# A change to a kernel

A Trainium2 kernel in raw Bass. Each change is traced through the code before it is run; then its result is given, and at the end why.

## The inputs

From the reference program:

~~~python
kernel_name = 'mk_seq_preln_d1_jaxref_r8_678c91'
~~~

The reference program's inputs, by name, type and shape:

~~~text
L0_attn_x: float32 [4, 512, 128]
L0_attn_wq: float32 [128, 128]
L0_attn_w_down: float32 [128, 64]
L0_attn_wk_up: float32 [64, 128]
L0_attn_wv_up: float32 [64, 128]
L0_attn_wo: float32 [128, 128]
L0_ffn_gate_w: float32 [8, 128]
L0_ffn_expert_bias: float32 [8]
L0_ffn_w1: float32 [8, 128, 352]
L0_ffn_w2: float32 [8, 352, 128]
L0_ffn_w3: float32 [8, 128, 352]
~~~

## The kernel

This version passes the check below. Parts that the changes do not touch are left out, as marked.

~~~python
from contextlib import ExitStack
import numpy as np
import concourse.bass as bass
from concourse import mybir
F32 = mybir.dt.float32
BF16 = mybir.dt.bfloat16
U32 = mybir.dt.uint32
I32 = mybir.dt.int32
ALU = mybir.AluOpType
ACT = mybir.ActivationFunctionType
AXX = mybir.AxisListType.X
P = 128
NB, T, E = 4, 512, 128
H = 16
D = E // H
L = E // 2
PAGE = 32
NPAGE = T // PAGE
QT = T // P
NT = NB * QT
EPS = 1e-5
SCALE = 1.0 / float(np.sqrt(D))
PARTS = 3
STEP = 4
MASKS = PARTS * D
SHIFT_ROW = STEP * MASKS
ROWS = SHIFT_ROW + PARTS
BIG = 2.0 ** 126
HG = 4
NHG = H // HG
NU = NB * NHG
RING = 3
VR = 16
AUG = 32
NE, HID = 8, 352
HJ = [(0, 128), (128, 128), (256, 96)]
HP = 3 * P
REGION = NB * T + P
EARLY = (2 * (NB - 1) * T - NE * (P - 1)) // P // 4 * 4
PADS = T + P
NBLK = (2 * NB * T + NE * (P - 1)) // P
LATE = NBLK - EARLY
LATE_ROOM = LATE + -LATE % 4
YRING = 8
ROW = E + 1
NOWHERE = 1 << 20
UNITS = ([(3, a, 1) for a in range(HG)] + [(2, a, 1) for a in range(HG)] + [(1, a, 2) for a in range(0, HG, 2)] + [(0, 0, HG)])
NM = len(UNITS)
def by_dimension(w):
    v = np.asarray(w).reshape(w.shape[0], H, D // 2, 2)
    own = v.transpose(0, 2, 3, 1).reshape(w.shape[0], E)
    swapped = v[..., ::-1].transpose(0, 2, 3, 1).reshape(w.shape[0], E)
    return np.stack([own, swapped], 1)
def weights(wq, w_down, wk_up, wv_up, wo, gate_w):
    return {
        "l_wq": np.ascontiguousarray(by_dimension(wq).reshape(E, 2 * E)),
        "l_wkv": np.ascontiguousarray(np.concatenate(
            [np.asarray(w_down).T, by_dimension(wk_up).reshape(L, 2 * E), np.asarray(wv_up)], 1)),
        "l_wo": np.ascontiguousarray(np.asarray(wo)),
        "l_gate": np.ascontiguousarray(np.asarray(gate_w).T),
    }
def constants():
# ... lines 63 to 71 left out
    rows = np.arange(MASKS)[:, None]
# ... lines 73 to 76 left out
    return {
        "c_rope": rope.reshape(P, 2 * T),
        "c_krows": np.tile(k_rows, (1, H)).astype(bf),
        "c_ones": np.ones((PARTS, H * T), np.float32).astype(bf),
        "c_qrows": np.tile(q_rows, (1, H)).astype(bf),
        "c_eye": np.eye(P, dtype=np.float32),
        "c_eye16": np.eye(P).astype(bf),
        "c_count": np.stack([np.triu(np.ones((P, P)), 1), np.ones((P, P))], 1).astype(bf),
        "c_expert": np.tile(np.stack([np.arange(NE), REGION * np.arange(NE)]).astype(np.float32), (P, 1, 1)),
        "c_table": np.concatenate([
            np.repeat(np.arange(LATE_ROOM), NE), np.tril(np.ones((NE, NE))).ravel(), REGION * np.arange(NE + 1),
            P * np.arange(LATE_ROOM), np.tile(8.0 ** np.arange(4), LATE_ROOM // 4)]).astype(np.float32)[None],
        "c_dest": ((np.arange(2)[None, None] * P + np.arange(P)[:, None, None]) * NT
                   + np.arange(NT)[None, :, None]).astype(np.int32),
        "c_pad": pad,
    }
def build_block(nc, x, expert_bias, w1, w2, w3, out, l_wq, l_wkv, l_wo, l_gate,
                c_rope, c_krows, c_ones, c_qrows, c_eye, c_eye16, c_count, c_expert, c_table, c_dest, c_pad):
    ds = bass.ds
    with ExitStack() as ctx:
        def sb(name, shape, dt=F32):
            return ctx.enter_context(nc.sbuf_tensor(name, shape, dt))
        def ps(name, shape, dt=F32):
            return ctx.enter_context(nc.psum_tensor(name, shape, dt))
        def sem(name):
            return ctx.enter_context(nc.semaphore(name))
        q_dram = nc.dram_tensor("q_dram", (NB, PARTS, P, T), BF16, kind="Internal").ap()
        k_dram = nc.dram_tensor("k_dram", (NB, PARTS, PARTS, P, T), BF16, kind="Internal").ap()
        rows_dram = nc.dram_tensor("rows_dram", ((NE + 1) * REGION, ROW), F32, kind="Internal").ap()
        y_dram = nc.dram_tensor("y_dram", (2 * NB * T, E), F32, kind="Internal").ap()
        stack = sb("stack", [P, 2, RING, H * T], BF16)
        q_stack, k_stack = stack[:, 0], stack[:, 1]
        x_sb = sb("x_sb", [P, NT, E])
        xn = sb("xn", [P, QT, E])
        split_area = sb("split_area", [P, 4, T])
        v_aug = sb("v_aug", [P, 2, QT * H * VR + VR])
        work = sb("work", [P, 8 * T])
        rope = sb("rope", [P, 2, T])
        parts = sb("parts", [P, 2, 2, PARTS, T], BF16)
# ... lines 116 to 121 left out
        rows = sb("rows", [P, 2, QT, ROW])
# ... lines 123 to 135 left out
        SR = PARTS * HG * QT
# ... lines 137 to 154 left out
        place = sb("place", [P, 2, QT], U32)
        prob = work[:, :].rearrange("p (s g t) -> p s g t", s=2, g=HG)
        q_area = work[:, 0:4 * T].rearrange("p (k t) -> p k t", k=4)
        wkv = work[0:L, 4 * T:4 * T + 4 * E]
        SEQ = H * T // 2
        area = stack[:, :, :, :].rearrange("p w r n -> p (w r n)").bitcast(F32)
        place_of = lambda w, r: area[:, (w * RING + r) * SEQ:(w * RING + r + 1) * SEQ]
        w13 = [place_of(w, 1)[:, 0:NE * HID].rearrange("p (e n) -> p e n", e=NE) for w in range(2)]
        w2_sb = place_of(0, 2)[:, 0:NE * 3 * E].rearrange("p (e j n) -> p e j n", e=NE, j=3)
        y_sb = place_of(0, 0).rearrange("p (k t e) -> p k t e", k=2, e=E)
        assert max(NE * HID, NE * 3 * E, 2 * NT * E) <= SEQ
        block_area, cut = place_of(1, 2), [0]
        def of_block_area(*dims):
            a = cut[0]
            cut[0] += int(np.prod(dims))
            assert cut[0] <= SEQ
            return block_area[:, a:cut[0]].rearrange("p (s n) -> p s n", s=dims[0])
        blk = of_block_area(4, ROW)
        blkT = of_block_area(2, P)
# ... lines 174 to 176 left out
        y_rows = of_block_area(YRING, E)
        where = of_block_area(YRING, 1).bitcast(U32)
# ... lines 179 to 207 left out
        bank_filled, bank_read = sem("bank_filled"), sem("bank_read")
# ... lines 209 to 212 left out
        taken_ready, rows_ready, place_ready = sem("taken_ready"), sem("rows_ready"), sem("place_ready")
        best_found, rows_counted = sem("best_found"), sem("rows_counted")
        rows_sent = sem("rows_sent")
        table_step, table_ready = sem("table_step"), sem("table_ready")
        blk_loaded = [sem(f"blk_loaded{k}") for k in range(4)]
        where_done, blkT_ps, blkT_copied = sem("where_done"), sem("blkT_ps"), sem("blkT_copied")
        up_done, gate_done, hid_done = sem("up_done"), sem("gate_done"), sem("hid_done")
        hidT_ps, hidT_copied, down_done, y_ready = sem("hidT_ps"), sem("hidT_copied"), sem("down_done"), sem("y_ready")
        y_sent = [sem(f"y_sent{k}") for k in range(YRING)]
        y_loaded = [sem(f"y_loaded{b}") for b in range(NB)]
        y_added, out_ready, out_saved = sem("y_added"), sem("out_ready"), sem("out_saved")
        block = ctx.enter_context(nc.Block())
        x_tiles = x.rearrange("b (t p) e -> p (b t) e", p=P)
        out_tiles = out.rearrange("b (t p) e -> p (b t) e", p=P)
        def tiles(b):
            return slice(QT * b, QT * (b + 1))
        def filled(what, n):
            return BANK_USE[what, n] + 1
        def chain_parts(c):
            b = chain_batch(c)
            return parts[:, b % 2, chain_which(c)]
        def save_part(queue, b, w, part):
            if w == 0:
                queue.dma_start(q_dram[b, part], parts[:, b % 2, 0, part, :]).then_inc(parts_saved[b][0], 16)
            else:
                own = parts[:, b % 2, 1, part, :].unsqueeze(1).to_broadcast([P, PARTS, T])
                queue.dma_start(k_dram[b, part].rearrange("k p t -> p k t"), own).then_inc(parts_saved[b][1], 16)
        def load_stack(queue, b, w, cols, loaded):
            for j in range(PARTS):
                src = (q_dram[b], k_dram[b, j])[w].rearrange("k (d h) t -> (k d) (h t)", d=D)
                to = (q_stack, k_stack)[w][j:SHIFT_ROW:STEP, b % RING, cols]
                queue.dma_start(to, src[:, cols]).then_inc(loaded, 16)
        every, first, others = slice(0, H * T), slice(0, HG * T), slice(HG * T, H * T)
        y_tok = y_dram.rearrange("(k p t) e -> p k t e", k=2, t=NT)
        def load_results(queue, b):
            if b < 2:
                for k in range(YRING):
                    queue.wait_ge(y_sent[k], 16 * len(range(k, NBLK, YRING)))
            queue.dma_start(y_sb[:, :, tiles(b), :], y_tok[:, :, tiles(b), :]).then_inc(y_loaded[b], 16)
        @block.sync
        def _(sp):
            sp.dma_start(x_sb[:, tiles(0), :], x_tiles[:, tiles(0), :]).then_inc(x_loaded[0], 16)
            sp.dma_start(wkv, l_wkv).then_inc(wkv_loaded, 16)
            sp.dma_start(x_sb[:, tiles(1), :], x_tiles[:, tiles(1), :]).then_inc(x_loaded[1], 16)
            def mask_rows(r):
                sp.dma_start(q_stack[PARTS:SHIFT_ROW:STEP, r, :], c_qrows).then_inc(rows_loaded[r], 16)
                sp.dma_start(k_stack[PARTS:SHIFT_ROW:STEP, r, :], c_krows).then_inc(rows_loaded[r], 16)
                sp.dma_start(k_stack[SHIFT_ROW:ROWS, r, :], c_ones).then_inc(rows_loaded[r], 16)
            mask_rows(0)
            for part in range(PARTS):
# ... lines 263 to 266 left out
            load_stack(sp, 0, 0, others, stack_loaded[0])
            sp.dma_start(x_sb[:, tiles(2), :], x_tiles[:, tiles(2), :]).then_inc(x_loaded[2], 16)
            mask_rows(1)
            def load_shift(u):
                b, hg = divmod(u, NHG)
                sp.wait_ge(bank_read, filled("shift", u))
                to = q_stack[SHIFT_ROW:ROWS, b % RING, hg * HG * T:(hg + 1) * HG * T]
                sp.dma_start(to.rearrange("k (c q) -> k c q", q=P), shiftT[:, u % 2, :]).then_inc(shift_loaded[u % 2], 16)
            for u in range(NU):
# ... lines 276 to 282 left out
                    if u == LOAD_AFTER[c]:
                        if b >= RING:
                            sp.wait_ge(pv_done, QT * NHG * (b - RING + 1))
                        sp.wait_ge(parts_saved[b][w], 16 * PARTS)
                        load_stack(sp, b, w, every, stack_loaded[b])
                if u == 0:
                    sp.dma_start(x_sb[:, tiles(3), :], x_tiles[:, tiles(3), :]).then_inc(x_loaded[3], 16)
                if u == 1:
                    mask_rows(2)
                    sp.dma_start(rows_dram[NE * REGION:NE * REGION + P, :], c_pad[0:P, :]).then_inc(pad_saved, 16)
                if u == 2:
                    for dst, src in ((wo_sb[:], l_wo), (gwT[:], l_gate),
                                     (bias_sb[:], expert_bias.unsqueeze(0).to_broadcast([P, NE])),
                                     (count[:], c_count), (expert[:], c_expert), (table_in[:], c_table), (dest[:], c_dest)):
                        sp.dma_start(dst, src).then_inc(r_loaded, 16)
            def pad(e):
                sp.wait_ge(rows_counted, 1)
                row = sp.value_load(free_row[0:1, e:e + 1], min_val=e * REGION, max_val=(e + 1) * REGION - PADS)
                sp.dma_start(rows_dram[ds(row, PADS), :], c_pad).then_inc(pad_saved, 16)
            def load_block(n):
                if n in FIRST_OF_TABLE:
                    i = FIRST_OF_TABLE.index(n)
                    sp.wait_ge(table_ready, 2 * i + 1)
                    sp.wait_ge(rows_sent, 16 * 2 * QT * (NB - 1 + i))
                if n >= 4:
                    sp.wait_ge(blkT_ps, n - 3)
                    sp.wait_ge(where_done, n - 3)
                row = sp.value_load(first_rows[0:1, n:n + 1], min_val=0, max_val=NE * REGION)
                sp.dma_start(blk[:, n % 4, :], rows_dram[ds(row, P), :]).then_inc(blk_loaded[n % 4], 16)
            for e in range(NE):
                pad(e)
            for n in range(4):
                load_block(n)
            for what, n in LAST_STEPS:
                if what == "turn blk" and n + 4 < NBLK:
                    load_block(n + 4)
            for b in (0, 2):
                load_results(sp, b)
            for b in range(NB):
                sp.wait_ge(out_ready, b + 1)
                sp.dma_start(out_tiles[:, tiles(b), :], x_sb[:, tiles(b), :]).then_inc(out_saved, 16)
            sp.wait_ge(out_saved, 16 * NB)
        @block.gpsimd
        def _(pool):
            nc.gpsimd.memset(half[:], -0.5).then_inc(half_set, 1)
            def deviation(b):
                pool.wait_ge(half_set, 1)
                pool.wait_ge(var_done, b + 1)
                nc.gpsimd.tensor_tensor(rstd[:, tiles(b)], veps[:, tiles(b)], half[:], ALU.pow).then_inc(rstd_done, 1)
            def normalise(b):
                pool.wait_ge(rstd_done, b + 1)
                if b == 1:
                    pool.wait_ge(xT_ps, 1)
                else:
                    pool.wait_ge(bank_filled, filled("x", b - 1))
                for j in range(QT):
                    t = b * QT + j
                    nc.gpsimd.tensor_scalar(xn[:, j], x_sb[:, t], moments[:, t, 0:1], rstd[:, t:t + 1],
                                            ALU.subtract, ALU.mult).then_inc(xn_ready, 1)
            rotated, rest = split_area[:, 2], split_area[:, 3]
            def add_products(c):
                if c == 0:
                    pool.wait_ge(rope_read, 2)
                else:
                    pool.wait_ge(bank_read, filled("project", 2 * c + 3))
                if c:
                    pool.wait_ge(rest_done, c)
                    pool.wait_ge(part0_done, c)
                nc.gpsimd.tensor_tensor(rotated, split_area[:, 0], split_area[:, 1], ALU.add).then_inc(sum_done, 1)
            def take_part0(c):
                pool.wait_ge(sum_done, c + 1)
                pool.wait_ge(part0_done, c + 1)
                if c:
                    pool.wait_ge(part2_done, c)
                nc.gpsimd.tensor_tensor(rest, rotated, chain_parts(c)[:, 0], ALU.subtract).then_inc(rest_done, 1)
            def take_part1(c):
                pool.wait_ge(rest_done, c + 1)
                pool.wait_ge(part1_done, c + 1)
                nc.gpsimd.tensor_tensor(chain_parts(c)[:, 2], rest, chain_parts(c)[:, 1], ALU.subtract).then_inc(part2_done, 1)
            def split(c):
                add_products(c)
                take_part0(c)
                take_part1(c)
            def second_deviation(b):
                pool.wait_ge(var2, b + 1)
                nc.gpsimd.tensor_tensor(rstd[:, 0:QT], veps[:, 0:QT], half[:], ALU.pow).then_inc(rstd2, 1)
            def second_norm(b):
                pool.wait_ge(rstd2, b + 1)
                if b:
                    pool.wait_ge(bank_filled, filled("turn", b - 1))
                    pool.wait_ge(rows_ready, 2 * QT * b)
                for j in range(QT):
                    nc.gpsimd.tensor_scalar(xn2[:, j], x_sb[:, b * QT + j, :], moments[:, j, 0:1], rstd[:, j:j + 1],
                                            ALU.subtract, ALU.mult).then_inc(xn2_ready, 1)
            def send_rows(m):
                b, j = divmod(m, QT)
                pool.wait_ge(place_ready, b + 1)
                if m == QT * (NB - 1):
                    pool.wait_ge(pad_saved, 16 * (NE + 1))
                for k in range(2):
                    pool.wait_ge(rows_ready, 2 * m + k + 1)
                    nc.gpsimd.indirect_dma_start(
                        out=rows_dram, out_offset=bass.IndirectOffsetOnAxis(ap=place[:, k, j:j + 1], axis=0),
                        in_=rows[:, k, j, :], in_offset=None).then_inc(rows_sent, 16)
            deviation(0)
            deviation(1)
# ... lines 389 to 395 left out
                normalise(b)
                split(2 * b - 1)
                split(2 * b)
            for b in range(NB - 1):
                second_deviation(b)
                if b < NORMS_BY_POOL:
                    second_norm(b)
                for j in range(QT):
                    send_rows(QT * b + j)
            def send_result(n):
                k = n % YRING
                pool.wait_ge(where_done, n + 1)
                pool.wait_ge(y_ready, n + 1)
                nc.gpsimd.indirect_dma_start(
                    out=y_dram, out_offset=bass.IndirectOffsetOnAxis(ap=where[:, k, :], axis=0),
                    in_=y_rows[:, k, :], in_offset=None, bounds_check=2 * NB * T - 1,
                    oob_is_err=False).then_inc(y_sent[k], 16)
            for what, n in LAST_STEPS:
                if what == "out":
                    second_deviation(n)
                elif what == "send":
                    send_rows(n)
                elif what == "down":
                    send_result(n)
        @block.scalar
        def _(act):
            act.dma_start(eye[:], c_eye).then_inc(eye_loaded, 16)
            act.dma_start(w_proj[:, 0:2, :].rearrange("p i e -> p (i e)"), l_wq).then_inc(wq_loaded, 16)
            act.dma_start(rope[:].rearrange("p k t -> p (k t)"), c_rope).then_inc(rope_loaded, 16)
            act.dma_start(eye16[:], c_eye16).then_inc(eye16_loaded, 16)
            def copy_xT(b, bank):
                if b == 0:
                    act.wait_ge(xT_ps, 1)
                else:
                    act.wait_ge(bank_filled, filled("x", b))
                if b >= 2:
                    act.wait_ge(bank_filled, filled("v", b - 2))
                nc.scalar.copy(xT[:, b % 2, :], bank).then_inc(xT_copied if b == 0 else bank_read, 1)
            def round_part0(c):
                b = chain_batch(c)
                act.wait_ge(sum_done, c + 1)
                if b >= 2:
                    act.wait_ge(parts_saved[b - 2][chain_which(c)], 16 * PARTS)
                nc.scalar.copy(chain_parts(c)[:, 0], split_area[:, 2]).then_inc(part0_done, 1)
            def round_part1(c):
                act.wait_ge(rest_done, c + 1)
                nc.scalar.copy(chain_parts(c)[:, 1], split_area[:, 3]).then_inc(part1_done, 1)
            def copy_v(b):
                act.wait_ge(bank_filled, filled("v", b))
                if b >= 2:
                    act.wait_ge(pv_done, QT * NHG * (b - 1))
                to = v_aug[:, b % 2, 0:QT * H * VR].rearrange("p (n r) -> p n r", r=VR)
                nc.scalar.copy(to[:, :, 0:D], ps_m[:, :].rearrange("p (n d) -> p n d", d=D)).then_inc(bank_read, 1)
            def exponential(p):
                v, j = divmod(p, 2)
                n = T - P * (v % QT)
                if j == 0 and v >= 2:
                    act.wait_ge(pv_done, v - 1)
                act.wait_ge(scores_ready, p + 1)
                nc.scalar.activation(prob[:, v % 2, 2 * j:2 * j + 2, 0:n], ps_b2[:, j, :, 0:n], ACT.Exp,
                                     scale=SCALE).then_inc(exp_done, 1)
            def copy_heads(u):
                act.wait_ge(pv_done, QT * (u + 1))
                if u >= 2:
                    act.wait_ge(bank_filled, filled("heads", u - 2))
                nc.scalar.copy(heads_sb[:, u % 2, :], ps_o[:]).then_inc(heads_copied, 1)
            def copy_bank(what, b, to):
                act.wait_ge(bank_filled, filled(what, b))
                nc.scalar.copy(to[:], ps_m[:]).then_inc(bank_read, 1)
            def exp_gate(b):
                act.wait_ge(bank_read, filled("logits", b))
                nc.scalar.activation(route[:, 2], route[:, 1], ACT.Exp).then_inc(gate_exp, 1)
            def scale_rows(b, js):
                act.wait_ge(xn2_ready, QT * (b + 1))
                act.wait_ge(route_step, STEPS_PER_ROUTE * b + STEPS_TO_SCORES)
                if b:
                    act.wait_ge(rows_sent, 16 * 2 * QT * b)
                for j in js:
                    for k in range(2):
                        nc.scalar.activation(rows[:, k, j, 0:E], xn2[:, j], ACT.Copy,
                                             scale=picked[:, 0, k, j:j + 1]).then_inc(rows_ready, 1)
            def load_experts(b):
                act.wait_ge(pv_done, QT * NHG * (b + 1))
                if b == 1:
                    for w, src in enumerate((w1, w3)):
                        act.dma_start(w13[w], src.rearrange("e k n -> k e n")).then_inc(experts_loaded, 16)
                else:
                    for j, (j0, nj) in enumerate(HJ):
                        act.dma_start(w2_sb[0:nj, :, j, :], w2[:, j0:j0 + nj, :].rearrange("e k n -> k e n")).then_inc(experts_loaded, 16)
            def save_keys(part):
                act.wait_ge((part0_done, part1_done, part2_done)[part], 1)
                save_part(act, 0, 1, part)
# ... lines 488 to 496 left out
            def copy_blkT(n):
                act.wait_ge(blkT_ps, n + 1)
                if n >= 2:
                    act.wait_ge(up_done, n - 1)
                nc.scalar.copy(blkT[:, n % 2, :], ps_o[:, 0:P]).then_inc(blkT_copied, 1)
            def silu(n):
                act.wait_ge(up_done, n + 1)
                if n >= 2:
                    act.wait_ge(hid_done, n - 1)
                nc.scalar.activation(gate[:, n % 2, :], ps_b[:, 2 * (n % 2), 0:HID], ACT.Silu).then_inc(gate_done, 1)
            def copy_hidT(n):
                act.wait_ge(hidT_ps, n + 1)
                if n >= 2:
                    act.wait_ge(down_done, n - 1)
                nc.scalar.copy(hidT[:, n % 2, :], ps_a[:, n % 2, 0:HP]).then_inc(hidT_copied, 1)
            for what, n in STEPS + LAST_STEPS:
# ... lines 513 to 521 left out
                    copy_v(n)
                elif what == "scores":
                    exponential(n)
                elif what == "gather":
                    copy_heads(n)
                elif what == "attn":
                    copy_bank("attn", n, attnT)
                elif what == "turn":
                    copy_bank("turn", n, xn2T)
                elif what == "gate exp":
                    exp_gate(n)
                elif what == "scale":
                    scale_rows(n, range(0, 2))
                elif what == "scale others":
                    scale_rows(n, range(2, QT))
                elif what == "experts":
                    load_experts(n)
                elif what == "turn blk":
                    copy_blkT(n)
                elif what == "up":
                    silu(n)
                elif what == "turn hid":
                    copy_hidT(n)
            for b in (1, 3):
                load_results(act, b)
        @block.vector
        def _(dve):
            def norm_stats(b):
                dve.wait_ge(x_loaded[b], 16)
                if b:
                    dve.wait_ge(moments_done, QT * b)
                for j in range(QT):
                    nc.vector.bn_stats(stats[:, j, :], x_sb[:, b * QT + j, :]).then_inc(stats_done, 1)
                for j in range(QT):
                    t = b * QT + j
                    dve.wait_ge(stats_done, t + 1)
                    nc.vector.bn_aggr(moments[:, t, :], stats[:, j, :]).then_inc(moments_done, 1)
                dve.wait_ge(moments_done, QT * (b + 1))
                nc.vector.tensor_scalar(veps[:, tiles(b)], moments[:, tiles(b), 1], EPS, None, ALU.add).then_inc(var_done, 1)
            def norm(b):
                dve.wait_ge(rstd_done, b + 1)
                for j in range(QT):
                    t = b * QT + j
                    nc.vector.tensor_scalar(xn[:, j], x_sb[:, t], moments[:, t, 0:1], rstd[:, t:t + 1],
                                            ALU.subtract, ALU.mult).then_inc(xn_ready, 1)
            def rotate(i, to):
                dve.wait_ge(proj_done, (i + 2) % 4 + 1)
                nc.vector.tensor_tensor(to, ps_b[:, i], rope[:, i % 2], ALU.mult).then_inc(rope_read, 1)
            def split_queries():
                own = parts[:, 0, 0]
                dve.wait_ge(rope_read, 4)
                nc.vector.tensor_tensor(q_area[:, 2], q_area[:, 0], q_area[:, 1], ALU.add).then_inc(q_step, 1)
                dve.wait_ge(q_step, 1)
                nc.vector.tensor_copy(own[:, 0], q_area[:, 2]).then_inc(q_step, 1)
# ... lines 576 to 582 left out
            def rotate_late(n):
                b, i = divmod(n, 4)
                dve.wait_ge(sum_done, 2 * b - 1 + i // 2)
                dve.wait_ge(bank_filled, filled("project", n))
                nc.vector.tensor_tensor(split_area[:, i % 2], ps_m[:], rope[:, i % 2], ALU.mult).then_inc(bank_read, 1)
            def maximum(m):
                u, n = divmod(m, NM)
                qt, a, nh = UNITS[n]
                to = negmax[:, u % 2, :].rearrange("p (a q) -> p a q", a=HG)
                dve.wait_ge(max_scores, m + 1)
                nc.vector.tensor_reduce(to[:, a:a + nh, qt],
                                        ps_a[:, m % 2, 0:nh * P * (qt + 1)].rearrange("p (a k) -> p a k", a=nh),
                                        AXX, ALU.max, negate=True).then_inc(max_read, 1)
            def split_maxima(u):
                own, done = negmax[:, u % 2], 4 * u
                dve.wait_ge(max_read, NM * (u + 1))
                if u:
                    dve.wait_ge(bank_filled, filled("shift", u - 1))
                nc.vector.tensor_copy(shift[:, 0], own).then_inc(shift_step, 1)
                dve.wait_ge(shift_step, done + 1)
# ... lines 603 to 608 left out
            def copy_shiftT(u):
                dve.wait_ge(bank_filled, filled("shift", u))
                if u >= 2:
                    dve.wait_ge(shift_loaded[u % 2], 16 * (u // 2))
                nc.vector.tensor_copy(shiftT[:, u % 2, :], shiftT_ps).then_inc(bank_read, 1)
            def normalise_heads(u):
                b, hg = divmod(u, NHG)
                dve.wait_ge(bank_filled, filled("heads", u))
                if u:
                    dve.wait_ge(bank_read, filled("heads", u - 1))
                nc.vector.reciprocal(inverse_sums[:], heads_ps[:, :, :, D:D + 1]).then_inc(inv_done, 1)
                dve.wait_ge(inv_done, u + 1)
                to = attn[:, :, hg * HG * D:(hg + 1) * HG * D].rearrange("p q (a d) -> p q a d", a=HG)
                nc.vector.tensor_tensor(to, heads_ps[:, :, :, 0:D], inverse_sums[:].to_broadcast([P, QT, HG, D]),
                                        ALU.mult).then_inc(bank_read, 1)
            per = lambda a: a.rearrange("p (t e) -> p t e", e=NE)
            over = lambda a: a.to_broadcast([P, QT, NE])
            R = [per(route[:, k]) for k in range(12)]
# ... lines 627 to 631 left out
            def routed(instruction):
                n_step[0] += 1
                instruction.then_inc(route_step, 1)
                dve.wait_ge(route_step, n_step[0])
            def add_residual(b):
                xb = x_sb[:, tiles(b), :].rearrange("p t e -> p (t e)")
                dve.wait_ge(bank_filled, filled("out", b))
                nc.vector.tensor_tensor(xb, ps_m[:], xb, ALU.add).then_inc(bank_read, 1)
                dve.wait_ge(bank_read, filled("out", b))
                for j in range(QT):
                    nc.vector.bn_stats(stats[:, j, :], x_sb[:, b * QT + j, :]).then_inc(stats2, 1)
                dve.wait_ge(stats2, b * QT + QT)
                for j in range(QT):
                    nc.vector.bn_aggr(moments[:, j, :], stats[:, j, :]).then_inc(moments2, 1)
                dve.wait_ge(moments2, b * QT + QT)
                nc.vector.tensor_scalar(veps[:, 0:QT], moments[:, 0:QT, 1], EPS, None, ALU.add).then_inc(var2, 1)
            def second_norm(b):
                dve.wait_ge(rstd2, b + 1)
                dve.wait_ge(bank_filled, filled("turn", b - 1))
                dve.wait_ge(rows_ready, 2 * QT * b)
                for j in range(QT):
                    nc.vector.tensor_scalar(xn2[:, j], x_sb[:, b * QT + j, :], moments[:, j, 0:1], rstd[:, j:j + 1],
                                            ALU.subtract, ALU.mult).then_inc(xn2_ready, 1)
            def gate_input(b):
                if b == 0:
                    dve.wait_ge(r_loaded, R_LOADS)
                dve.wait_ge(bank_filled, filled("logits", b))
                routed(nc.vector.tensor_reduce(largest, logits, AXX, ALU.max))
                nc.vector.tensor_tensor(R[1], logits, over(largest), ALU.subtract).then_inc(bank_read, 1)
            def choose(b):
                dve.wait_ge(gate_exp, b + 1)
                if b:
                    dve.wait_ge(rows_ready, 2 * QT * b)
                routed(nc.vector.tensor_reduce(total, R[2], AXX, ALU.add))
                routed(nc.vector.reciprocal(inverse, total))
                routed(nc.vector.tensor_tensor(R[3], R[2], over(inverse), ALU.mult))
                routed(nc.vector.tensor_tensor(R[4], R[3], bias_sb[:].unsqueeze(1).to_broadcast([P, QT, NE]), ALU.add))
                for j in range(QT):
                    nc.vector.max(R[5][:, j], R[4][:, j]).then_inc(best_found, 1)
# ... lines 671 to 716 left out
            S = [narrow[:, k] for k in range(8)]
            e1 = lambda k: S[k][:, 0:NE]
            n_table = [0]
            def tabled(instruction):
                n_table[0] += 1
                instruction.then_inc(table_step, 1)
                dve.wait_ge(table_step, n_table[0])
            def begin_at_regions():
                dve.wait_ge(r_loaded, R_LOADS)
                nc.vector.memset(early[:], 0.0).then_inc(early_set, 1)
                nc.vector.tensor_copy(begin[:], region).then_inc(early_set, 1)
                nc.vector.memset(step[:], float(REGION)).then_inc(early_set, 1)
                dve.wait_ge(early_set, 3)
            def make_table(at, room, whole):
# ... lines 731 to 737 left out
                if whole:
                    tabled(nc.vector.tensor_scalar(e1(5), e1(5), float(EARLY), None, ALU.min))
                    nc.vector.tensor_copy(e1(4)[:, 0:1], e1(5)[:, 0:1]).then_inc(early_set, 1)
                    tabled(nc.vector.tensor_tensor(e1(4)[:, 1:NE], e1(5)[:, 1:NE], e1(5)[:, 0:NE - 1], ALU.subtract))
                    dve.wait_ge(early_set, 4 + at // EARLY)
                tabled(nc.vector.tensor_scalar(e1(6), e1(4), -float(P), None, ALU.mult))
                tabled(nc.vector.tensor_tensor(e1(7), e1(6), step[:], ALU.add))
# ... lines 745 to 749 left out
                nc.vector.tensor_scalar(first_rows[:, at:at + room], S[1][:, 0:room], begin[:, 0:1], float(NE * REGION),
                                        ALU.add, ALU.min).then_inc(table_ready, 1)
                tabled(nc.vector.tensor_reduce(S[2][:, 0:room], ended, AXX, ALU.add))
                tabled(nc.vector.tensor_scalar(S[3][:, 0:room], S[2][:, 0:room], float(NE - 1), None, ALU.min))
# ... lines 754 to 756 left out
                if whole:
                    dve.wait_ge(table_ready, 2 * (at // EARLY) + 2)
                    tabled(nc.vector.tensor_tensor(early[:, 0:NE], early[:, 0:NE], e1(4), ALU.add))
                    tabled(nc.vector.tensor_scalar(begin[:], early[:], float(P), None, ALU.mult))
                    tabled(nc.vector.tensor_tensor(begin[:], begin[:], region, ALU.add))
                    tabled(nc.vector.tensor_tensor(step[:], begin[:, 1:NE + 1], begin[:, 0:NE], ALU.subtract))
            def keep_where(n):
                dve.wait_ge(blk_loaded[n % 4], n // 4 * 16 + 16)
                if n >= YRING:
                    dve.wait_ge(y_sent[n % YRING], n // YRING * 16)
                nc.vector.tensor_copy(where[:, n % YRING, :], blk[:, n % 4, E:E + 1].bitcast(U32)).then_inc(where_done, 1)
            def product(n):
                dve.wait_ge(gate_done, n + 1)
                if n >= 2:
                    dve.wait_ge(hidT_ps, n - 1)
                nc.vector.tensor_tensor(hid[:, n % 2, :], ps_b[:, 2 * (n % 2) + 1, 0:HID], gate[:, n % 2, :],
                                        ALU.mult).then_inc(hid_done, 1)
            def result(n):
                dve.wait_ge(down_done, n + 1)
                nc.vector.tensor_copy(y_rows[:, n % YRING, :], ps_a[:, n % 2, HP:HP + E]).then_inc(y_ready, 1)
            for what, n in STEPS + LAST_STEPS:
                if what == "max":
# ... lines 779 to 801 left out
                elif what == "table":
                    if n == 0:
                        begin_at_regions()
                    make_table(*TABLES[n])
                elif what == "up":
                    keep_where(n)
                    product(n)
                elif what == "down":
                    result(n)
            for b in range(NB):
                dve.wait_ge(y_loaded[b], 16)
                nc.vector.tensor_tensor(x_sb[:, tiles(b), :], x_sb[:, tiles(b), :], y_sb[:, 0, tiles(b), :], ALU.add).then_inc(y_added, 1)
                dve.wait_ge(y_added, b + 1)
                nc.vector.tensor_tensor(x_sb[:, tiles(b), :], x_sb[:, tiles(b), :], y_sb[:, 1, tiles(b), :], ALU.add).then_inc(out_ready, 1)
        @block.tensor
        def _(pe):
            def take_bank(what, n):
                if BANK_USE[what, n]:
                    pe.wait_ge(bank_read, BANK_USE[what, n])
            def turn_x(b):
                pe.wait_ge(xn_ready, b * QT + QT)
                bank = ps_m if b else ps_o
                if b:
                    take_bank("x", b)
                for j in range(QT):
                    last = nc.tensor.transpose(bank[:, j * P:(j + 1) * P], xn[:, j, :], eye[:])
                last.then_inc(bank_filled if b else xT_ps, 1)
            def project(i):
                pe.wait_ge(xT_copied, 1)
                if i == 0:
                    pe.wait_ge(wq_loaded, 16)
                if i == 2:
                    pe.wait_ge(bank_read, filled("wkv", 0))
                nc.tensor.matmul(ps_b[:, i], w_proj[:, i], xT[:, 0, :], start=True, stop=True).then_inc(proj_done, 1)
            def project_late(n):
                take_bank("project", n)
                nc.tensor.matmul(ps_m[:], w_proj[:, n % 4], xT[:, n // 4 % 2, :], start=True, stop=True).then_inc(bank_filled, 1)
            def project_v(b):
                take_bank("v", b)
                for j in range(QT):
                    last = nc.tensor.matmul(ps_m[:, j * P:(j + 1) * P], xT[:, b % 2, j * P:(j + 1) * P], w_proj[:, 4], start=True, stop=True)
                last.then_inc(bank_filled, 1)
            def qs(b, h, t0, n, rows):
                return q_stack[0:rows, b % RING, h * T + t0:h * T + t0 + n]
            def ks(b, h, t0, n, rows):
                return k_stack[0:rows, b % RING, h * T + t0:h * T + t0 + n]
# ... lines 848 to 868 left out
            def transpose_shift(u):
                if u == 0:
                    pe.wait_ge(eye16_loaded, 16)
                pe.wait_ge(shift_step, 4 * u + 4)
                take_bank("shift", u)
                nc.tensor.transpose(shiftT_ps, shift[:, :, :].rearrange("p k c -> p (k c)"), eye16[:]).then_inc(bank_filled, 1)
# ... lines 875 to 904 left out
            def turn_heads(u):
                pe.wait_ge(heads_copied, u + 1)
                take_bank("heads", u)
                for j in range(QT):
                    last = nc.tensor.transpose(ps_m[:, j * P:(j + 1) * P], heads_sb[:, u % 2, j * P:(j + 1) * P], eye[:])
                last.then_inc(bank_filled, 1)
            def turn_attn(b):
                take_bank("attn", b)
                for j in range(QT):
                    last = nc.tensor.transpose(ps_m[:, j * P:(j + 1) * P], attn[:, j, :], eye[:])
                last.then_inc(bank_filled, 1)
            def out_project(b):
                if b == 0:
                    pe.wait_ge(r_loaded, R_LOADS)
                take_bank("out", b)
                for j in range(QT):
                    last = nc.tensor.matmul(ps_m[:, j * P:(j + 1) * P], attnT[:, j * P:(j + 1) * P], wo_sb[:], start=True, stop=True)
                last.then_inc(bank_filled, 1)
            def turn_xn2(b):
                pe.wait_ge(xn2_ready, QT * (b + 1))
                take_bank("turn", b)
                for j in range(QT):
                    last = nc.tensor.transpose(ps_m[:, j * P:(j + 1) * P], xn2[:, j, :], eye[:])
                last.then_inc(bank_filled, 1)
            def gate_logits(b):
                take_bank("logits", b)
                for j in range(QT):
                    last = nc.tensor.matmul(ps_m[:, j * NE:(j + 1) * NE], xn2T[:, j * P:(j + 1) * P], gwT[:], start=True, stop=True)
                last.then_inc(bank_filled, 1)
            def ranks(b):
                pe.wait_ge(taken_ready, b + 1)
                take_bank("ranks", b)
                for i in range(QT):
                    here = ps_m[:, i * NE:(i + 1) * NE]
                    nc.tensor.matmul(here, count[:, 0], taken[:, i * NE:(i + 1) * NE], start=True, stop=(i == 0))
                    for j in range(i):
                        nc.tensor.matmul(here, count[:, 1], taken[:, j * NE:(j + 1) * NE], start=False, stop=(j == i - 1))
                for j in range(QT):
                    last = nc.tensor.matmul(ps_m[:, QT * NE:QT * NE + NE], count[:, 1], taken[:, j * NE:(j + 1) * NE],
                                            start=(j == 0), stop=(j == QT - 1))
                last.then_inc(bank_filled, 1)
# ... lines 946 to 952 left out
            def turn_blk(n):
                if n == 0:
                    pe.wait_ge(heads_copied, NU)
                pe.wait_ge(blk_loaded[n % 4], 16 * (n // 4 + 1))
                if n:
                    pe.wait_ge(blkT_copied, n)
                nc.tensor.transpose(ps_o[:, 0:P], blk[:, n % 4, 0:E], eye[:]).then_inc(blkT_ps, 1)
            of = []
            def experts_of(p):
                if 4 * p in FIRST_OF_TABLE:
                    pe.wait_ge(table_ready, 2 * FIRST_OF_TABLE.index(4 * p) + 2)
                packed = pe.value_load(experts[0:1, p:p + 1], min_val=0, max_val=NE ** 4 - 1)
                return [(packed >> 3 * i) & (NE - 1) for i in range(4)]
# ... lines 966 to 978 left out
            def turn_hid(n):
                if n == 0:
                    pe.wait_ge(max_read, NM * NU)
                pe.wait_ge(hid_done, n + 1)
                if n >= 2:
                    pe.wait_ge(y_ready, n - 1)
                for j, (j0, nj) in enumerate(HJ):
                    last = nc.tensor.transpose(ps_a[0:nj, n % 2, j * P:(j + 1) * P], hid[:, n % 2, j0:j0 + nj], eye[:])
                last.then_inc(hidT_ps, 1)
            def down(n):
                pe.wait_ge(hidT_copied, n + 1)
                for j, (j0, nj) in enumerate(HJ):
                    last = nc.tensor.matmul(ps_a[:, n % 2, HP:HP + E], hidT[0:nj, n % 2, j * P:(j + 1) * P], w2_sb[0:nj, ds(of[n], 1), j, :],
                                            start=(j == 0), stop=(j == 2))
                last.then_inc(down_done, 1)
# ... lines 994 to 1028 left out
MAX_PER_STEP = (4, 3, 2, 2)
SHIFT_LATER = 0
NORMS_BY_POOL = 2
assert sum(MAX_PER_STEP) == NM
SAVE_AFTER = {1: 0, 2: 0, 3: 3, 4: 4, 5: 7, 6: 8}
LOAD_AFTER = {1: 1, 2: 1, 3: 5, 4: 6, 5: 9, 6: 10}
TABLES = ((0, EARLY, True), (EARLY, LATE_ROOM, False))
FIRST_OF_TABLE = [at for at, room, whole in TABLES]
# ... lines 1037 to 1057 left out
        def maximum(more):
            nonlocal m
            if more:
                order.append(("max", m))
                m += 1
# ... lines 1063 to 1079 left out
    def blocks(k):
        nonlocal done
        for n in range(done, done + k):
            if n + 1 < NBLK:
                order.append(("turn blk", n + 1))
            order.append(("up", n))
            if n >= 1:
                order.append(("turn hid", n - 1))
            if n >= 2:
                order.append(("down", n - 2))
        done += k
# ... lines 1091 to 1097 left out
STEPS, LAST_STEPS = steps(), last_steps()
BANK_STAGES = ("shift", "heads", "x", "project", "v", "attn", "out", "turn", "logits", "ranks")
BANK_USE = {use: n for n, use in enumerate(
    [("wkv", 0), ("v", 0)] + [(what, n) for what, n in STEPS + LAST_STEPS if what in BANK_STAGES])}
def chain_batch(c):
    return (c + 1) // 2
def chain_which(c):
    return (c + 1) % 2
R_LOADS = 16 * 7
STACK_DMAS = 16 * 2 * PARTS
STEPS_PER_ROUTE, STEPS_TO_SCORES = 18, 12
_PLAIN = ["L0_attn_x", "L0_ffn_expert_bias", "L0_ffn_w1", "L0_ffn_w2", "L0_ffn_w3"]
_LAID_OUT = ["L0_attn_wq", "L0_attn_w_down", "L0_attn_wk_up", "L0_attn_wv_up", "L0_attn_wo", "L0_ffn_gate_w"]
def kernel(**inputs):
# ... lines 1112 to 1115 left out
    for name in _PLAIN:
        a = np.ascontiguousarray(inputs[name])
        arrays[name] = a
        args.append(nc.dram_tensor(name, a.shape, mybir.dt.from_np(a.dtype), kind="ExternalInput").ap())
    laid_out = weights(*[inputs[name] for name in _LAID_OUT])
    out = nc.dram_tensor("out", (NB, T, E), F32, kind="ExternalOutput").ap()
    consts = {}
    for name, a in (laid_out | constants()).items():
        arrays[name] = a
        consts[name] = nc.dram_tensor(name, a.shape, mybir.dt.from_np(a.dtype), kind="ExternalInput").ap()
# ... lines 1126 to 1129 left out
~~~

## The check

Each version is built for the chip and then run in the instruction-level simulator with its race detector on. The run must end, and the outputs must be finite and agree with the reference within bounds. A version can fail by a data race, a semaphore race, a deadlock, NaN or inf, wrong values, a read of memory that it has not written, or a refusal by the build. The simulator fills memory that was never written with NaN and refuses most reads of bytes that still belong to an earlier tile.

## Change 1, to the kernel above

~~~diff
--- before.py
+++ after.py
@@ -86,12 +86,12 @@
         "c_table": np.concatenate([
             np.repeat(np.arange(LATE_ROOM), NE), np.tril(np.ones((NE, NE))).ravel(), REGION * np.arange(NE + 1),
             P * np.arange(LATE_ROOM), np.tile(8.0 ** np.arange(4), LATE_ROOM // 4)]).astype(np.float32)[None],
-        "c_dest": ((np.arange(2)[None, None] * P + np.arange(P)[:, None, None]) * NT
-                   + np.arange(NT)[None, :, None]).astype(np.int32),
+        "c_dest": (np.arange(P)[:, None, None] + np.arange(NT)[None, :, None] * P + np.zeros((1, 1, 2))).astype(np.int32),
+        "c_zero": np.zeros((P, E), np.float32),
         "c_pad": pad,
     }
 def build_block(nc, x, expert_bias, w1, w2, w3, out, l_wq, l_wkv, l_wo, l_gate,
-                c_rope, c_krows, c_ones, c_qrows, c_eye, c_eye16, c_count, c_expert, c_table, c_dest, c_pad):
+                c_rope, c_krows, c_ones, c_qrows, c_eye, c_eye16, c_count, c_expert, c_table, c_dest, c_zero, c_pad):
     ds = bass.ds
     with ExitStack() as ctx:
         def sb(name, shape, dt=F32):
@@ -103,7 +103,7 @@
         q_dram = nc.dram_tensor("q_dram", (NB, PARTS, P, T), BF16, kind="Internal").ap()
         k_dram = nc.dram_tensor("k_dram", (NB, PARTS, PARTS, P, T), BF16, kind="Internal").ap()
         rows_dram = nc.dram_tensor("rows_dram", ((NE + 1) * REGION, ROW), F32, kind="Internal").ap()
-        y_dram = nc.dram_tensor("y_dram", (2 * NB * T, E), F32, kind="Internal").ap()
+        other_dram = nc.dram_tensor("other_dram", (NB * T, E), F32, kind="Internal").ap()
         stack = sb("stack", [P, 2, RING, H * T], BF16)
         q_stack, k_stack = stack[:, 0], stack[:, 1]
         x_sb = sb("x_sb", [P, NT, E])
@@ -161,7 +161,6 @@
         place_of = lambda w, r: area[:, (w * RING + r) * SEQ:(w * RING + r + 1) * SEQ]
         w13 = [place_of(w, 1)[:, 0:NE * HID].rearrange("p (e n) -> p e n", e=NE) for w in range(2)]
         w2_sb = place_of(0, 2)[:, 0:NE * 3 * E].rearrange("p (e j n) -> p e j n", e=NE, j=3)
-        y_sb = place_of(0, 0).rearrange("p (k t e) -> p k t e", k=2, e=E)
         assert max(NE * HID, NE * 3 * E, 2 * NT * E) <= SEQ
         block_area, cut = place_of(1, 2), [0]
         def of_block_area(*dims):
@@ -219,8 +218,7 @@
         up_done, gate_done, hid_done = sem("up_done"), sem("gate_done"), sem("hid_done")
         hidT_ps, hidT_copied, down_done, y_ready = sem("hidT_ps"), sem("hidT_copied"), sem("down_done"), sem("y_ready")
         y_sent = [sem(f"y_sent{k}") for k in range(YRING)]
-        y_loaded = [sem(f"y_loaded{b}") for b in range(NB)]
-        y_added, out_ready, out_saved = sem("y_added"), sem("out_ready"), sem("out_saved")
+        x_saved, zeros_saved, out_saved = sem("x_saved"), sem("zeros_saved"), sem("out_saved")
         block = ctx.enter_context(nc.Block())
         x_tiles = x.rearrange("b (t p) e -> p (b t) e", p=P)
         out_tiles = out.rearrange("b (t p) e -> p (b t) e", p=P)
@@ -243,12 +241,6 @@
                 to = (q_stack, k_stack)[w][j:SHIFT_ROW:STEP, b % RING, cols]
                 queue.dma_start(to, src[:, cols]).then_inc(loaded, 16)
         every, first, others = slice(0, H * T), slice(0, HG * T), slice(HG * T, H * T)
-        y_tok = y_dram.rearrange("(k p t) e -> p k t e", k=2, t=NT)
-        def load_results(queue, b):
-            if b < 2:
-                for k in range(YRING):
-                    queue.wait_ge(y_sent[k], 16 * len(range(k, NBLK, YRING)))
-            queue.dma_start(y_sb[:, :, tiles(b), :], y_tok[:, :, tiles(b), :]).then_inc(y_loaded[b], 16)
         @block.sync
         def _(sp):
             sp.dma_start(x_sb[:, tiles(0), :], x_tiles[:, tiles(0), :]).then_inc(x_loaded[0], 16)
@@ -289,6 +281,8 @@
                     sp.dma_start(x_sb[:, tiles(3), :], x_tiles[:, tiles(3), :]).then_inc(x_loaded[3], 16)
                 if u == 1:
                     mask_rows(2)
+                    sp.dma_start(other_dram.rearrange("(t p) e -> p t e", p=P),
+                                 c_zero.unsqueeze(1).to_broadcast([P, NT, E])).then_inc(zeros_saved, 16)
                     sp.dma_start(rows_dram[NE * REGION:NE * REGION + P, :], c_pad[0:P, :]).then_inc(pad_saved, 16)
                 if u == 2:
                     for dst, src in ((wo_sb[:], l_wo), (gwT[:], l_gate),
@@ -316,12 +310,6 @@
             for what, n in LAST_STEPS:
                 if what == "turn blk" and n + 4 < NBLK:
                     load_block(n + 4)
-            for b in (0, 2):
-                load_results(sp, b)
-            for b in range(NB):
-                sp.wait_ge(out_ready, b + 1)
-                sp.dma_start(out_tiles[:, tiles(b), :], x_sb[:, tiles(b), :]).then_inc(out_saved, 16)
-            sp.wait_ge(out_saved, 16 * NB)
         @block.gpsimd
         def _(pool):
             nc.gpsimd.memset(half[:], -0.5).then_inc(half_set, 1)
@@ -402,14 +390,20 @@
                     second_norm(b)
                 for j in range(QT):
                     send_rows(QT * b + j)
+            out_rows = out.rearrange("b t e -> (b t) e")
             def send_result(n):
                 k = n % YRING
                 pool.wait_ge(where_done, n + 1)
                 pool.wait_ge(y_ready, n + 1)
+                pool.wait_ge(x_saved, 16 * NB if n >= EARLY else 16 * (NB - 1))
+                if n < 2:
+                    pool.wait_ge(zeros_saved, 16)
+                else:
+                    pool.wait_ge(y_sent[(n - 2) % YRING], 16 * ((n - 2) // YRING + 1))
                 nc.gpsimd.indirect_dma_start(
-                    out=y_dram, out_offset=bass.IndirectOffsetOnAxis(ap=where[:, k, :], axis=0),
-                    in_=y_rows[:, k, :], in_offset=None, bounds_check=2 * NB * T - 1,
-                    oob_is_err=False).then_inc(y_sent[k], 16)
+                    out=(out_rows, other_dram)[n % 2], out_offset=bass.IndirectOffsetOnAxis(ap=where[:, k, :], axis=0),
+                    in_=y_rows[:, k, :], in_offset=None, bounds_check=NB * T - 1,
+                    oob_is_err=False, compute_op=ALU.add).then_inc(y_sent[k], 16)
             for what, n in LAST_STEPS:
                 if what == "out":
                     second_deviation(n)
@@ -417,6 +411,11 @@
                     send_rows(n)
                 elif what == "down":
                     send_result(n)
+            for n in (NBLK - 2, NBLK - 1):
+                pool.wait_ge(y_sent[n % YRING], 16 * (n // YRING + 1))
+            pool.dma_start(out_rows.rearrange("(p t) e -> p (t e)", p=P), other_dram.rearrange("(p t) e -> p (t e)", p=P),
+                           accum_op=ALU.add).then_inc(out_saved, 16)
+            pool.wait_ge(out_saved, 16)
         @block.scalar
         def _(act):
             act.dma_start(eye[:], c_eye).then_inc(eye_loaded, 16)
@@ -462,6 +461,9 @@
             def copy_bank(what, b, to):
                 act.wait_ge(bank_filled, filled(what, b))
                 nc.scalar.copy(to[:], ps_m[:]).then_inc(bank_read, 1)
+            def save_x(b):
+                act.wait_ge(bank_read, filled("out", b))
+                act.dma_start(out_tiles[:, tiles(b), :], x_sb[:, tiles(b), :]).then_inc(x_saved, 16)
             def exp_gate(b):
                 act.wait_ge(bank_read, filled("logits", b))
                 nc.scalar.activation(route[:, 2], route[:, 1], ACT.Exp).then_inc(gate_exp, 1)
@@ -528,6 +530,7 @@
                     copy_bank("attn", n, attnT)
                 elif what == "turn":
                     copy_bank("turn", n, xn2T)
+                    save_x(n)
                 elif what == "gate exp":
                     exp_gate(n)
                 elif what == "scale":
@@ -542,8 +545,6 @@
                     silu(n)
                 elif what == "turn hid":
                     copy_hidT(n)
-            for b in (1, 3):
-                load_results(act, b)
         @block.vector
         def _(dve):
             def norm_stats(b):
@@ -808,11 +809,6 @@
                     product(n)
                 elif what == "down":
                     result(n)
-            for b in range(NB):
-                dve.wait_ge(y_loaded[b], 16)
-                nc.vector.tensor_tensor(x_sb[:, tiles(b), :], x_sb[:, tiles(b), :], y_sb[:, 0, tiles(b), :], ALU.add).then_inc(y_added, 1)
-                dve.wait_ge(y_added, b + 1)
-                nc.vector.tensor_tensor(x_sb[:, tiles(b), :], x_sb[:, tiles(b), :], y_sb[:, 1, tiles(b), :], ALU.add).then_inc(out_ready, 1)
         @block.tensor
         def _(pe):
             def take_bank(what, n):
~~~

### Trace

1. Diff, in order.
- `c_dest`: values change to `p + P*t`, with the same value for both k. `c_zero` [128,128] F32 is new and becomes a parameter.
- `y_dram` (4096 rows) gives way to `other_dram` (2048 rows).
- `y_sb`, `y_loaded`, `y_added`, `out_ready` and `load_results` go; `x_saved` and `zeros_saved` come.
- SP: a DRAM-to-DRAM zero fill at u == 1; the result loads and the output stores go.
- Pool: `send_result` gains waits on `x_saved`, `zeros_saved` and `y_sent`, alternates its target, and accumulates. A final accumulating DMA follows.
- Act: `save_x(b)` after the turn copy, adding 16 to `x_saved`.
- Vector: the closing additions go.

2. Indices. `x_tiles` uses `b (t p) e -> p (b t) e`, so tile t, partition p is token `t*128 + p`. The new `c_dest` gives this value. Its shape is (P,1,1)+(1,NT,1)+(1,1,2) = [128,16,2] as before, and `astype(np.int32)` undoes the float from `np.zeros`. Tile 15, partition 127 gives 2047, and `bounds_check=NB * T - 1` is 2047. A pad index of `NOWHERE` = 1048576 would fall outside; the line building `pad` is left out. Both choices of a token now address one row, so the additions need order.

3. Zero fill. Destination `p t e` is [128,16,128], and so is the broadcast of `c_zero`. Repeating a source is allowed. Can an odd send precede it? `send_result(0)` and `send_result(1)` wait `zeros_saved` 16, one DMA's full count, on the in-order Pool stream. First read of `other_dram` closed.

4. Duplicate rows within one scatter. The Trainium skill (DMA page) says duplicates inside one accumulating scatter lose additions. A block of 128 rows comes from one expert's region, and the two choices of one token are different experts, by the printed region layout; the selection lines are left out. Pads are dropped as out of bounds. No printed line gives a repeated live row.

5. Order between scatters. `EARLY` = (3072 - 1016)//128 = 16, rounded to 16; `NBLK` = (4096 + 1016)//128 = 39. n=0 adds to `out`, n=1 to `other_dram`. n=2 waits `y_sent[0]` >= 16, which is block 0. n=10 waits `y_sent[0]` >= 32, blocks 0 and 8. n=38 waits `y_sent[4]` >= 16*(36//8+1) = 80, blocks 4, 12, 20, 28, 36. Same-tensor scatters are chained on full counts; neighbours n and n+1 use different tensors. Can two DMAs on one `y_sent` slot overlap? Block n+8 needs `where_done`, and `keep_where(n+8)` waits for `y_sent` of block n. Closed.

6. Final DMA. It waits `y_sent[5]` >= 80 (n=37) and `y_sent[6]` >= 80 (n=38), the heads of both chains. Each side is [128,2048] F32 in DRAM with no duplicate element. It is issued from Pool, where the skill places accumulation, and `out_saved` 16 closes it.

7. `save_x` against the residual. `add_residual(b)` writes `x_sb` from `ps_m` and increments `bank_read`; act waits `filled("out", b)` before its DMA. Later uses of `x_sb` are reads, the closing writes being removed. The source bytes are stable. The removed vector waits guarded only removed work.

8. Hang? `send_result(0)` needs x_saved 48, from turns 0 to 2. Their `second_deviation` calls precede Pool's LAST_STEPS loop, and `second_norm` runs on Pool or Vector. `send_result(16)` needs 64, hence turn 3; blocks of the late table already need the routing of batch 3, which comes after turn 3. No cycle in the printed lines; the order inside `last_steps` is left out.

9. The `x_saved` counts. The full wait for n >= 16 is 64, all four DMAs. For n < 16 the wait is `16 * (NB - 1)` = 48. Which increments may meet 48? Four DMAs carry `.then_inc(x_saved, 16)`. Before `save_x(3)` act waits only `bank_filled` for turn 3 and `bank_read` for out 3. Does either imply that `save_x(0..2)` have landed? These chains go through `xn2_ready`, `rstd2`, `rows_ready` and `rows_sent`; none contains `x_saved`. Its only waiter is Pool, in `send_result`.

10. Might Pool hold an `x_saved` wait before turn 3, so that act is ordered behind it? Turn 3 needs `second_deviation(3)`, a Pool instruction. If `last_steps` put a down step before the "out" 3 step, Pool would have passed 48 before `rstd2` reached 4. That placement is left out. If "out" comes first, `save_x(3)` can be in flight with `save_x(2)` while Pool waits at 48. Even with a down step first, ordering would rest on that hidden sequence.

11. How the counts mix. Each DMA raises its semaphore by up to 16 engines' separate increments. With 0 and 1 landed (32), 10 from DMA 2 and 6 from DMA 3 also give 48. The DMA page of the Trainium skill says that issue on one queue is not completion order, and that two DMAs in flight on one semaphore let a partial count pass early. Pool would then accumulate into `out` rows of batch 2 that `save_x(2)` has yet to write.

12. Comparison with another partial wait, `rows_sent` >= 384. `scale_rows(3)` waits `rows_sent` 16*8*3 = 384 before the batch 3 rows exist, and `send_rows(12)` waits `rows_ready`. So no batch 3 send can contribute to 384. `blk_loaded` and `y_sent` have a semaphore per slot, each reused after its wait. The wait at 48 has no such guard.

13. Batch 3 rows of `out` against early scatters. Early blocks come from the table made after batches 0 to 2, so their live indices are below 1536, while `save_x(3)` writes rows 1536 to 2047. Disjoint addresses; closed apart from the left-out table lines.

14. Weighing. Indices, zero fill, accumulation chains and final sum hold. The unclosed place is `pool.wait_ge(x_saved, ... 16 * (NB - 1))`, which increments of the fourth store can help to meet. By timing, the first three stores have probably landed, so the values would likely be right; the fault is one of semaphore ordering. The forecast is a semaphore race, with doubt over the hidden step order and over how the detector treats DMAs of one queue.

Verdict before the run: it fails with a semaphore race (chance of passing: 40 in 100).

### Result

The version was refused by the build.

~~~text
AssertionError: dma_start(accum_op=add): each DMA descriptor would accumulate 16384 source elements, over the DGE compute engine's limit of 2048 (NEURON_ISA_TPB_DMA_MAX_CCE_ELEMENT); on TRN2 such a descriptor aborts, hangs or returns wrong sums. Pass max_dma_last_dim=8192 (bytes) or smaller to split the rows.
  line 1122, in kernel: build_block(nc, *args, out, **consts)
  line 313, in build_block: @block.gpsimd
  line 416, in _: pool.dma_start(out_rows.rearrange("(p t) e -> p (t e)", p=P), other_dram.rearrange("(p t) e -> p (t e)", p=P),
~~~

## Trying a fix

The build refuses the closing `pool.dma_start` with `accum_op=ALU.add`: one descriptor would accumulate 16384 source elements, and the limit is 2048. Both views, `(p t) e -> p (t e)`, have 128 rows of 16 * 128 = 2048 F32 elements, so a row alone would fit. But the rows lie end to end in DRAM. The whole is 128 * 2048 = 262144 elements, and 262144 / 16 = 16384, so likely the contiguous range was merged and cut into 16 pieces. Change 1 added this DMA. A repair has to bound each descriptor's run; 8192 bytes are 2048 F32 elements, the number that the message gives. Capping this call keeps one DMA and one completion count. The accumulating scatter in `send_result` moves rows of 128 elements and needs no cap; the zero fill does not accumulate.

~~~diff
--- before.py
+++ after.py
@@ -415,5 +415,5 @@
                 pool.wait_ge(y_sent[n % YRING], 16 * (n // YRING + 1))
             pool.dma_start(out_rows.rearrange("(p t) e -> p (t e)", p=P), other_dram.rearrange("(p t) e -> p (t e)", p=P),
-                           accum_op=ALU.add).then_inc(out_saved, 16)
+                           accum_op=ALU.add, max_dma_last_dim=8192).then_inc(out_saved, 16)
             pool.wait_ge(out_saved, 16)
         @block.scalar
~~~

The cap of 8192 bytes gives descriptors of 2048 elements, exactly the limit, so the refusal should go. Every element is still named once, and `out_saved` still rises by 16. The refusal may have hidden a second fault: the partial wait on `x_saved` for 48 is safe only if the fourth store is ordered after it or after the first three. That depends on left-out steps, and the accumulating scatters are untested too. Chance of passing: 60 in 100.

The patched version failed with a semaphore race.

~~~text
SemaphoreRace: Activation (I-2005) increments semaphore 196:x_saved from 48 to 64 and is not ordered after Pool (I-1162)'s wait for it >= 48, which can be met by Activation (I-1903) (incremented it to 48) and also by this update: on hardware the wait may pass after either.
~~~

### A second try, on top of the first

The first fault is gone: the build now accepts the capped DMA, and a fault that the refusal hid shows. It is the one of steps 9 to 11. Each `save_x` adds 16 to `x_saved`; the message's update from 48 to 64 is the fourth, `save_x(3)`, and Activation I-1903, which reached 48, is `save_x(2)`. Pool I-1162 waits for 16 * (NB - 1) = 48 in `send_result` with n below `EARLY`. Before the fourth store, act waits only on `bank_filled` and `bank_read`, which say nothing of the earlier stores, so its increments can stand in for theirs. A repair can order the fourth store after those counted increments. Waiting for 48 on act just before it does so, whatever the left-out step order, and needs no second semaphore. The wait for 64 counts every store and is sound.

~~~diff
--- before.py
+++ after.py
@@ -464,4 +464,6 @@
             def save_x(b):
                 act.wait_ge(bank_read, filled("out", b))
+                if b == NB - 1:
+                    act.wait_ge(x_saved, 16 * (NB - 1))
                 act.dma_start(out_tiles[:, tiles(b), :], x_sb[:, tiles(b), :]).then_inc(x_saved, 16)
             def exp_gate(b):
~~~

With the new wait, only the first three stores can bring `x_saved` to 48, and the fourth is issued after all of them, so Pool's wait is exact. No cycle arises: those stores were issued earlier on act and depend on nothing after this wait. The scatter chains alternate targets and wait for full `y_sent` counts, and the closing sum follows both. Left are the accumulating DMAs' simulated values and the left-out steps. Chance of passing: 82 in 100.

The patched version passed the check.

The run confirms both hunks together for the check: the cap splits the accumulating DMA, and act's wait orders the fourth store after the counted ones. It does not show that rows were merged before the cap, and the patched version was not run on a chip. The patch cures both faults. It gives up the overlap of `save_x(3)`, and of act's steps behind it, with the landing of earlier stores.

## Why change 1 failed

The deciding rule comes from the build's message: a descriptor of an accumulating DMA has an element limit, whatever the row length as written. The DMA page of the Trainium skill gives the same CCE maximum for trn2. Before the change nothing accumulated in a DMA: Vector added the results in SBUF, and plain DMAs moved them.

The second rule is one of ordering: an increment that a wait does not count is safe when it is ordered after the wait, or after the increments that the wait counts. Before the change each `y_loaded[b]` had one DMA, and `out_saved` was awaited only for all four.

On a chip. The build refuses this version, so no program exists and nothing reaches a chip.

The trace in hindsight. Step 6 went wrong. It closed the final DMA on issuing engine and duplicates. It never set the element count against the compute unit's limit, although the DMA page of the Trainium skill states it. It also stopped at the written rows and did not ask how they become descriptors, although both sides are contiguous over a whole DRAM tensor and the same page describes contiguous patterns being split.

Steps 9 to 11 describe a second fault, and the run of the first try bears them out: once the build accepted the DMA, the detector reported the wait on `x_saved`. That report also settles the doubt of step 10, since it finds the fourth store not ordered after Pool's wait. The patched version orders that store after the first three and passes.

Step 14 repeats the slip of step 6 when it says that the "final sum" holds. It named a real fault at the wait for 48, but its forecast of the outcome missed because a refusal by the build comes before any race. The recounted arithmetic of steps 5 and 12 holds.

To carry over. When a change adds an accumulating DMA, work out the elements per descriptor after contiguous rows may have been merged and split into up to 16 parts, and compare that with the 2048-element CCE limit; the row length as written is not enough. A refusal by the build can hide a race, so keep the race that the trace found on the list.
